# A change to a kernel

A Trainium2 kernel in Tile for eight cores. Each change is traced through the code before it is run; then its result is given, and at the end why.

## The inputs

From the reference program:

~~~python
kernel_name = 'mk_conv_preact_d2_conv_nhwc192_93ac73'
~~~

The reference program's inputs, by name, type and shape, before any split over the cores:

~~~text
x: bfloat16 [32, 56, 56, 192]
L0_conv_qkv_weight: bfloat16 [576, 192]
L0_conv_qkv_bias: bfloat16 [576]
L0_conv_proj_weight: bfloat16 [192, 192]
L0_conv_proj_bias: bfloat16 [192]
L0_conv_rel_bias_table: bfloat16 [169, 6]
L1_conv_Wv: bfloat16 [192, 192]
L1_conv_Wa: bfloat16 [192, 486]
L1_conv_ba: bfloat16 [486]
L1_conv_Wp: bfloat16 [192, 192]
L1_conv_bp: bfloat16 [192]
~~~

## The kernel

This version passes the check below. Parts that the changes do not touch are left out, as marked.

~~~python
from contextlib import nullcontext
import numpy as np
import ml_dtypes
import concourse.bass as bass
from concourse import mybir
from concourse.libnrt import PhysicalAddress
from concourse.replica_groups import get_dma_mask_from_physical
BF = mybir.dt.bfloat16
F32 = mybir.dt.float32
ALU = mybir.AluOpType
ACTF = mybir.ActivationFunctionType
AX = mybir.AxisListType
NIMG = 4
HW = 56
T = HW * HW
C = 192
SC = 32 ** -0.5
PIT = 60
PP = 58
# ... lines 20 to 55 left out
def _ap(t, dims, off=0, p0=0):
    base = t.ap
    return bass.AP(t.tensor, t.offset + p0 * base[0][0] + off, dims)
def _compute(tc, ins, loc, nimg=NIMG, exchange=None):
    nc = tc.nc
    PE, DVE, ACT, POOL, SP = nc.tensor, nc.vector, nc.scalar, nc.gpsimd, nc.sync
    x = ins["x"].rearrange("b h w c -> b (h w) c")
    cs = {k: nc.inline_tensor(v, name="k_" + k) for k, v in _consts().items()}
    adram = nc.dram_tensor("adram", [nimg * 784, 1026], BF)
    with tc.sbuf_pool(name="res", bufs=1) as res, tc.sbuf_pool(name="w3", bufs=2) as w3:
        xT1 = res.tile([128, nimg, T], BF, name="xT1")
        xT2 = res.tile([128, nimg, T], BF, name="xT2")
        ident = res.tile([128, 128], BF, name="ident")
        gn = res.tile([128, 512], F32, name="gn")
        abd = [res.tile([128, 16, 756], BF, name=f"abd{i}") for i in range(2)]
        c0cm = tc.sbuf_pool(name="c0", bufs=1)
        c0 = c0cm.__enter__()
        wT1 = c0.tile([128, 576], BF, name="wT1")
# ... lines 74 to 165 stand in the diff
                DVE.bn_aggr(out=ag[64:128, 1, :], in_=st[64:128, 1])
                m2 = stp.tile([128, 2, 1], F32, name="m2")
                DVE.tensor_tensor(out=m2[:], in0=ag[:, :, 0:1], in1=ag[:, :, 0:1], op=ALU.mult)
                DVE.tensor_tensor(out=ag[:, :, 1:2], in0=ag[:, :, 1:2], in1=m2[:], op=ALU.add)
                hold.append(m2)
            def final1():
                ps = psp.tile([128, 512], F32, name=psp_name(psp))
                PE.matmul(ps[:, 0:2], gn[:, 0:128], ag[:, 0, :], start=True, stop=False)
                PE.matmul(ps[:, 0:2], gn[:, 128:256], ag[:, 1, :], start=False, stop=True)
                PE.matmul(ps[:, 2:4], gn[:, 256:384], ag[:, 0, :], start=True, stop=False)
                PE.matmul(ps[:, 2:4], gn[:, 384:512], ag[:, 1, :], start=False, stop=True)
                hold.append(ps)
            def final2():
                m2, ps = hold
                mv = stp.tile([128, 2, 2], F32, name="mv")
                DVE.tensor_copy(mv[:].rearrange("p a b -> p (a b)"), ps[:, 0:4])
# ... lines 182 to 191 stand in the diff
                DVE.tensor_scalar(out=y.bitcast(I32), in0=vr[:].bitcast(I32), scalar1=1, scalar2=None,
                                  op0=ALU.logical_shift_right)
# ... lines 194 to 207 stand in the diff
        xp2s = [res.tile([128, 57, PP], BF, name=f"xp2_{i}") for i in range(2)]
        pl1s = [res.tile([128, 784], BF, name=f"pl1_{i}") for i in range(2)]
        pl2s = [res.tile([128, 784], BF, name=f"pl2_{i}") for i in range(2)]
        ptmp = res.tile([128, 14, 56], F32, name="ptmp")
        gn2 = {b: [res.tile([128, 2, 2], F32, name=f"gn2_{b}")] for b in range(nimg)}
        def prep_stats(b, psp):
            return gn_pieces(w3, psp, xT1[:, b, :], xT2[:, b, :], gn2[b])
        def prep_norm(b):
            xp1, xp2, pl1, pl2 = xp1s[b % 2], xp2s[b % 2], pl1s[b % 2], pl2s[b % 2]
            r = gn2[b]
            out = []
            def norm(j, h):
                sb, xp, xt = r[0], (xp1, xp2)[j], (xT1, xT2)[j]
# ... lines 221 to 235 stand in the diff
            hold = []
            def first():
                L = psp.tile([128, 512], F32, name=psp_name(psp))
                hold.append(L)
                Lo = L[0:112, 0:486]
                PE.matmul(Lo, pl1[:, 112 * g:112 * g + 112], wa1[:], start=True, stop=False, skip_group_check=True)
                PE.matmul(Lo, pl2[:, 112 * g:112 * g + 112], wa2[:], start=False, stop=False, skip_group_check=True)
                nm = w3.tile([128, 54], BF, name="nm")
                hold.append(nm)
                DVE.tensor_reduce(out=nm[0:112], in_=Lo.rearrange("p (q h) -> p h q", q=9), axis=AX.X, op=ALU.max,
                                  negate=True)
            def second():
                L, nm = hold
                Lo = L[0:112, 0:486]
                PE.matmul(Lo, ident[0:112, 0:112], _ap(nm[:], [[54, 112], [0, 9], [1, 54]]), start=False, stop=True,
                          skip_group_check=True)
# ... lines 252 to 263 left out
                rb = w3.tile([128, 54], F32, name="rb")
# ... lines 265 to 273 left out
        def weights_all(b, psp):
            return [weights(b, g, psp) for g in range(7)]
        def begin(f):
            if isinstance(f, tuple):
                f[0]()
                return list(f[1:])
            f()
            return []
        def run_all(fs):
            for f in fs:
                for g in begin(f):
                    g()
        As = {}
        def abd_load(b, g0, g1):
            k = 2 if g0 == 4 else (b + (g0 == 2)) % 2
            A = abd[k]
            nt = 8 * (g1 - g0)
            for n in range(0, 14, 2):
                off = (b * 784 + 112 * g0 + n) * 1026
                src = bass.AP(adram[:, :].tensor, off, [[108, 18], [14 * 1026, nt], [1, 108]])
                SP.dma_start(out=A[9 * n:9 * n + 18, 0:nt, 54 * n:54 * n + 108], in_=src)
            for g in range(g0, g1):
                As[(b, g)] = (A, 8 * (g - g0), (16, 16, 8)[k] * 756)
        NCH = nimg * 8
        zall = res.tile([128, NCH * 24], F32, name="zall")
        ENG = {mybir.EngineType.PE, mybir.EngineType.DVE, mybir.EngineType.Activation, mybir.EngineType.Pool}
        def layer0(safe):
            tag = "s" if safe else "f"
            with (
                tc.sbuf_pool(name="a1" + tag, bufs=1) as a1,
                tc.sbuf_pool(name="a2" + tag, bufs=2) as a2,
                tc.psum_pool(name="psA" + tag, bufs=1) as psA,
                tc.psum_pool(name="psO" + tag, bufs=2) as psO,
                tc.psum_pool(name="psM" + tag, bufs=3) as psM,
            ):
                NB = 2
                pnames[id(psO)] = "O"
                xns = [[a1.tile([128, T + 16], BF, name=f"xn{j}_{i}") for j in range(2)] for i in range(2)]
# ... lines 312 to 317 stand in the diff
                    DVE.memset(t[:, :, 392:408], 0.0)
                for t in vts:
                    DVE.memset(t[:, :, :, 32:33], 1.0)
# ... lines 321 to 343 stand in the diff
                            xr = a2.tile([128, 192], BF, name="xr")
                            SP.dma_start(out=xr[0:112], in_=x[b, 112 * t:112 * t + 112, :])
                            for j, xt in enumerate((xT1, xT2)):
                                ps = psM.tile([128, 512], F32, name="mm")
                                PE.matmul(ps[:, 0:112], xr[0:112, 64 * j:64 * j + 128], ident[0:112, 0:112], start=True, stop=True)
                                DVE.tensor_copy(xt[:, b, 112 * t:112 * t + 112], ps[:, 0:112])
                    biasT = a1.tile([128, 6, 49], BF, name="biasT")
                    DVE.memset(biasT[:], 0.0)
                    ps = psM.tile([128, 512], F32, name="mm")
                    for p0 in (0, 64):
                        for h in range(6):
# ... lines 355 to 413 stand in the diff
                    first = True
                    for j in range(3):
                        st = True
                        if bia is not None:
                            PE.matmul(S[:, j, 0:392], ident[:], _ap(bia[:], [[294, 128], [49, 2], [0, 4], [1, 49]], 98 * j),
                                      start=True, stop=False, skip_group_check=True)
                            st = False
                        if wi == 7:
                            PE.matmul(S[:, j, 0:392], ident[:], _ap(msk[:], [[245, 128], [0, 2], [1, 196]]),
                                      start=st, stop=False, skip_group_check=True)
                        else:
                            o = S[:, j, 0:392].rearrange("p (a e) -> p a e", a=2)[:, :, 147:196]
                            PE.matmul(o, ident[:], _ap(msk[:], [[245, 128], [0, 2], [1, 49]], 196),
                                      start=st, stop=False, skip_group_check=True)
                    for pr in range(4):
                        for hh in range(2):
                            for r in range(3):
                                for par in range(2):
                                    c0 = 49 * (2 * pr + par)
# ... lines 433 to 446 left out
                def scores(ch):
                    P = Ps[ch % NB]
                    mx = None
                    if safe:
                        S = psA.tile([128, 3, 512], F32, name="S")
                        qk_mms(S, ch, 0, 2, biasT)
                        mx = a2.tile([128, 24], BF, name="mx")
                        DVE.tensor_reduce(out=mx[:].rearrange("p (j e) -> p j e", j=3),
                                          in_=S[:, :, 0:392].rearrange("p j (e n) -> p j e n", n=49),
                                          axis=AX.X, op=ALU.max, negate=True)
                    S = psA.tile([128, 3, 512], F32, name="S")
                    qk_mms(S, ch, 2, 0, bias if safe else None, mx)
                    ACT.activation(P[:, 0:1176].rearrange("p (j e) -> p j e", j=3), S[:, :, 0:392], ACTF.Exp)
                    if not safe:
                        pv = P[:, 0:1176].rearrange("p (h k n) -> p h k n", h=6, k=4)
                        POOL.tensor_tensor(out=pv, in0=pv, in1=_ap(expB[:], [[294, 128], [49, 6], [0, 4], [1, 49]]), op=ALU.mult)
# ... lines 463 to 465 left out
                    on = a2.tile([128, 4, 192], BF, name="on")
                    for hc in range(2):
                        O = psO.tile([128, 512], F32, name="O")
# ... lines 469 to 483 left out
                def transp(ch):
                    on = ons.pop(ch)
                    ot = []
                    for j in range(2):
                        ps = psM.tile([128, 512], F32, name="mm")
                        for pr in range(4):
                            PE.matmul(ps[:, 98 * pr:98 * pr + 98], on[:, pr, 64 * j:64 * j + 128], sel[:], start=True, stop=True)
                        o = a2.tile([128, 392], BF, name=f"o{j}")
                        ACT.activation(o[:], ps[:, 0:392], ACTF.Copy)
                        ot.append(o)
                    ots[ch] = ot
                def proj(ch):
                    b, wi = divmod(ch, 8)
                    ot = ots.pop(ch)
                    v1, v2 = (o[:].rearrange("p (w r c) -> p r w c", w=8, r=7) for o in ot)
                    for (l1, l2, dst, sl, j) in ((pT1[:, 0:128], pT2[:, 0:128], xT1, slice(0, 128), 0),
                                                 (pT1b[:], pT2b[:], xT2, slice(64, 128), 1)):
                        ps = psM.tile([128, 512], F32, name="mm")
                        po = ps[:, 0:392]
                        PE.matmul(po, l1, v1, start=True, stop=False)
                        PE.matmul(po, l2, v2, start=False, stop=True)
                        pv = po.rearrange("p (r c) -> p r c", r=7)
                        img = dst[sl, b, :].rearrange("p (r c) -> p r c", r=56)
                        rows = [(0, 7, 7 * wi + 3)] if wi < 7 else [(0, 4, 52), (4, 7, 0)]
                        for (ra, rb, u) in rows:
                            for (ca, cb, uc) in ((0, 53, 3), (53, 56, 0)):
# ... lines 510 to 587 stand in the diff
            tc.sbuf_pool(name="b2", bufs=2) as b2,
            tc.sbuf_pool(name="b3", bufs=3) as b3,
            tc.sbuf_pool(name="b4", bufs=4) as b4,
            tc.psum_pool(name="psY", bufs=2) as psY,
            tc.psum_pool(name="psN", bufs=4) as psN,
        ):
            pnames[id(psN)] = "mm"
            abd.append(b1.tile([128, 8, 756], BF, name="abd2"))
            for k in range(4):
                POOL.memset(abd[2][:].rearrange("p a b -> p (a b)").bitcast(F32)[:, 756 * k:756 * k + 756], 0.0)
            ys2s = [b1.tile([128, 448], BF, name=f"ys2_{i}") for i in range(2)]
            for t in ys2s:
# ... lines 600 to 618 left out
                vp = psN.tile([128, 512], F32, name="mm")
# ... lines 620 to 665 left out
                ps = psN.tile([128, 512], F32, name="mm")
# ... lines 667 to 685 left out
            def send_exchange():
                if sends and exchange is not None:
                    b, g, ob = sends.pop(0)
                    opened[7 * b + g](ob)
            rows = [(b, i) for b in range(nimg) for i in range(28)]
            with tc.manual_schedule(engines=ENG | {mybir.EngineType.SP}):
                im2col(*rows[0])
                im2col(*rows[1])
                values(*rows[0])
                tail, late = [], {}
                for t, (b, i) in enumerate(rows):
                    g, ii = divmod(i, 4)
# ... lines 698 to 705 stand in the diff
                            *st, fin = prep_stats(b + 2, psN)
                            for k, f in enumerate(st):
                                todo[(4, 5, 6, 7, 8, 9, 10)[k]] = (f, ())
                            todo[12] = (fin[0], tuple((1 + j, f) for j, f in enumerate(fin[1:])))
                    if i == 0 and b:
                        abd_load(b, 2, 4)
                    if i == 2:
                        abd_load(b, 4, 5)
                    if i == 9:
                        abd_load(b, 5, 7)
                    if i == 24 and b + 1 < nimg:
                        abd_load(b + 1, 0, 2)
# ... lines 718 to 748 left out
def kernel(tc, ins, outs):
# ... lines 750 to 760 left out
    def exchange(b, g, land):
        p0, n = 448 * g * C, 768
        block = tc.collective(replica_groups=[list(range(8))], shared_outs=[land], sems=1, alternate_barrier_sems=True)
# ... lines 764 to 779 left out
~~~

## The check

Each version is built for the chip and then run in the instruction-level simulator with its race detector on. The run must end, and the outputs must be finite and agree with the reference within bounds. A version can fail by a data race, a semaphore race, a deadlock, NaN or inf, wrong values, a read of memory that it has not written, or a refusal by the build. The simulator fills memory that was never written with NaN and refuses most reads of bytes that still belong to an earlier tile. Tile gives a tile its slot at its first write; tiles of one tag take their slots in the order in which the code first writes them, while other ready work may be reordered; a deadlock over slots is found when the kernel is built.

## Change 1, to the kernel above

~~~diff
--- before.py
+++ after.py
@@ -74,92 +74,97 @@
         wT2 = c0.tile([128, 576], BF, name="wT2")
         pT1 = c0.tile([128, 192], BF, name="pT1")
         pT2 = c0.tile([128, 192], BF, name="pT2")
-        SP.dma_start_transpose(out=xT1[:, 0, :], in_=x[0, :, 0:128])
-        SP.dma_start_transpose(out=xT2[:, 0, :], in_=x[0, :, 64:192])
-        SP.dma_start_transpose(out=wT1[:], in_=ins["L0_conv_qkv_weight"][:, 0:128])
-        SP.dma_start_transpose(out=wT2[:], in_=ins["L0_conv_qkv_weight"][:, 64:192])
-        SP.dma_start_transpose(out=pT1[:], in_=ins["L0_conv_proj_weight"][:, 0:128])
-        SP.dma_start_transpose(out=pT2[:], in_=ins["L0_conv_proj_weight"][:, 64:192])
-        for b in range(1, nimg):
-            SP.dma_start_transpose(out=xT1[:, b, :], in_=x[b, :, 0:128])
-            SP.dma_start_transpose(out=xT2[:, b, :], in_=x[b, :, 64:192])
-        ACT.dma_start(out=gn[:], in_=cs["gn"][:, :])
-        ACT.dma_start(out=ident[:], in_=cs["ident"][:, :])
-        POOL.memset(wT2[0:64, :], 0.0)
-        POOL.memset(pT2[0:64, :], 0.0)
         pT1b = c0.tile([128, 128], BF, name="pT1b")
         pT2b = c0.tile([128, 128], BF, name="pT2b")
-        POOL.memset(pT1b[:], 0.0)
-        POOL.memset(pT2b[:], 0.0)
-        POOL.tensor_copy(pT1b[:, 64:128], pT1[:, 128:192])
-        POOL.tensor_copy(pT2b[64:128, 64:128], pT2[64:128, 128:192])
         sel = c0.tile([128, 98], BF, name="sel")
-        POOL.dma_start(out=sel[:], in_=cs["sel"][:, :])
         msk = c0.tile([128, 245], BF, name="msk")
-        POOL.dma_start(out=msk[:], in_=cs["msk"][:, :])
-        tab1 = res.tile([128, 6], BF, name="tab1")
-        tab2 = res.tile([128, 6], BF, name="tab2")
-        POOL.dma_start(out=tab1[:], in_=ins["L0_conv_rel_bias_table"][0:128, :])
-        POOL.dma_start(out=tab2[0:41], in_=ins["L0_conv_rel_bias_table"][128:169, :])
-        qb = ins["L0_conv_qkv_bias"]
-        pb = ins["L0_conv_proj_bias"]
-        bcol = res.tile([128, 8], BF, name="bcol")
-        POOL.memset(bcol[:], 0.0)
-        def col(j, src, lo, n, p0=0):
-            POOL.dma_start(out=bcol[p0:p0 + n, j:j + 1], in_=src[lo:lo + n].unsqueeze(1))
-        for j in range(4):
-            col(j, qb, 96 * j, 96)
-        col(4, qb, 384, 128)
-        col(5, qb, 512, 64, 64)
-        col(6, pb, 0, 128)
-        col(7, pb, 128, 64, 64)
+        tab1 = c0.tile([128, 6], BF, name="tab1")
+        tab2 = c0.tile([128, 6], BF, name="tab2")
+        bcol = c0.tile([128, 8], BF, name="bcol")
+        wl = c0.tile([128, 486], BF, name="wl")
+        wl2 = c0.tile([128, 486], BF, name="wl2")
         wa1 = res.tile([128, 486], BF, name="wa1")
         wa2 = res.tile([128, 486], BF, name="wa2")
         wv1 = res.tile([128, 192], BF, name="wv1")
         wv2 = res.tile([128, 192], BF, name="wv2")
         wp1 = res.tile([128, 192], BF, name="wp1")
         wp2 = res.tile([128, 192], BF, name="wp2")
-        POOL.memset(wa2[:], 0.0)
-        POOL.memset(wv2[:], 0.0)
-        POOL.memset(wp2[:], 0.0)
-        with tc.sbuf_pool(name="stg", bufs=1) as stg:
-            wl = stg.tile([128, 486], BF, name="wl")
-            wl2 = stg.tile([128, 486], BF, name="wl2")
-            Wa = ins["L1_conv_Wa"]
-            POOL.dma_start(out=wl[:], in_=Wa[0:128, :])
-            POOL.dma_start(out=wl2[64:128], in_=Wa[128:192, :])
-            POOL.dma_start(out=wl2[0:1], in_=ins["L1_conv_ba"][:].unsqueeze(0))
+        pbias = c0.tile([128, 2], F32, name="pbias")
+        bias = res.tile([128, 6, 49], BF, name="bias")
+        expB = res.tile([128, 6, 49], BF, name="expB")
+        bqk = c0.tile([128, 4], F32, name="bqk")
+        qb = ins["L0_conv_qkv_bias"]
+        pb = ins["L0_conv_proj_bias"]
+        Wa = ins["L1_conv_Wa"]
+        def load_first():
+            SP.dma_start_transpose(out=xT1[:, 0, :], in_=x[0, :, 0:128])
+            SP.dma_start_transpose(out=xT2[:, 0, :], in_=x[0, :, 64:192])
+            SP.dma_start_transpose(out=wT1[:], in_=ins["L0_conv_qkv_weight"][:, 0:128])
+            SP.dma_start_transpose(out=wT2[:], in_=ins["L0_conv_qkv_weight"][:, 64:192])
+            SP.dma_start_transpose(out=pT1[:], in_=ins["L0_conv_proj_weight"][:, 0:128])
+            SP.dma_start_transpose(out=pT2[:], in_=ins["L0_conv_proj_weight"][:, 64:192])
+            for b in range(1, nimg):
+                SP.dma_start_transpose(out=xT1[:, b, :], in_=x[b, :, 0:128])
+                SP.dma_start_transpose(out=xT2[:, b, :], in_=x[b, :, 64:192])
+            POOL.memset(bcol[:], 0.0)
+            POOL.memset(pT1b[:], 0.0)
+            POOL.memset(pT2b[:], 0.0)
+            ACT.dma_start(out=gn[:], in_=cs["gn"][:, :])
+            ACT.dma_start(out=tab1[:], in_=ins["L0_conv_rel_bias_table"][0:128, :])
+            ACT.dma_start(out=tab2[0:41], in_=ins["L0_conv_rel_bias_table"][128:169, :])
+            ACT.dma_start(out=ident[:], in_=cs["ident"][:, :])
+            ACT.dma_start(out=msk[:], in_=cs["msk"][:, :])
+            ACT.dma_start(out=sel[:], in_=cs["sel"][:, :])
+            def col(j, src, lo, n, p0=0):
+                POOL.dma_start(out=bcol[p0:p0 + n, j:j + 1], in_=src[lo:lo + n].unsqueeze(1))
+            for j in range(4):
+                col(j, qb, 96 * j, 96)
+            col(4, qb, 384, 128)
+            col(5, qb, 512, 64, 64)
+            col(6, pb, 0, 128)
+            col(7, pb, 128, 64, 64)
+            POOL.memset(bias[:], 0.0)
+            POOL.memset(wT2[0:64, :], 0.0)
+            POOL.memset(pT2[0:64, :], 0.0)
+        def load_second():
+            POOL.tensor_copy(pT1b[:, 64:128], pT1[:, 128:192])
+            POOL.tensor_copy(pT2b[64:128, 64:128], pT2[64:128, 128:192])
+            POOL.memset(wa2[:], 0.0)
+            POOL.memset(wv2[:], 0.0)
+            POOL.memset(wp2[:], 0.0)
+            SP.dma_start(out=wl[:], in_=Wa[0:128, :])
+            SP.dma_start(out=wl2[64:128], in_=Wa[128:192, :])
+            SP.dma_start(out=wl2[0:1], in_=ins["L1_conv_ba"][:].unsqueeze(0))
+            SP.dma_start(out=wv1[:], in_=ins["L1_conv_Wv"][0:128, :])
+            SP.dma_start(out=wv2[64:128], in_=ins["L1_conv_Wv"][128:192, :])
+            SP.dma_start(out=wp1[:], in_=ins["L1_conv_Wp"][0:128, :])
+            SP.dma_start(out=wp2[64:128], in_=ins["L1_conv_Wp"][128:192, :])
+            SP.dma_start(out=wp2[0:1], in_=ins["L1_conv_bp"][:].unsqueeze(0))
+        def perms():
             def perm(dst, src, mul):
                 DVE.tensor_scalar(out=dst.rearrange("p (q h) -> p q h", q=9),
                                   in0=src.rearrange("p (h q) -> p q h", q=9),
                                   scalar1=mul, scalar2=None, op0=ALU.mult)
-            perm(wa1[:], wl[:], 0.25)
-            perm(wa2[64:128], wl2[64:128], 0.25)
-            perm(wa2[0:1], wl2[0:1], 1.0)
-        POOL.dma_start(out=wv1[:], in_=ins["L1_conv_Wv"][0:128, :])
-        POOL.dma_start(out=wv2[64:128], in_=ins["L1_conv_Wv"][128:192, :])
-        POOL.dma_start(out=wp1[:], in_=ins["L1_conv_Wp"][0:128, :])
-        POOL.dma_start(out=wp2[64:128], in_=ins["L1_conv_Wp"][128:192, :])
-        POOL.dma_start(out=wp2[0:1], in_=ins["L1_conv_bp"][:].unsqueeze(0))
-        pbias = res.tile([128, 2], F32, name="pbias")
-        bias = res.tile([128, 6, 49], BF, name="bias")
-        expB = res.tile([128, 6, 49], BF, name="expB")
-        POOL.memset(bias[:], 0.0)
-        bqk = res.tile([128, 4], F32, name="bqk")
-        DVE.tensor_scalar(out=bqk[0:96, 0:2], in0=bcol[0:96, 0:2], scalar1=SC, scalar2=None, op0=ALU.mult)
-        DVE.tensor_copy(bqk[0:96, 2:4], bcol[0:96, 2:4])
+            return [lambda: perm(wa1[:], wl[:], 0.25), lambda: perm(wa2[64:128], wl2[64:128], 0.25),
+                    lambda: perm(wa2[0:1], wl2[0:1], 1.0)]
         pnames = {}
         def psp_name(psp):
             return pnames[id(psp)]
-        def gn_pieces(stp, psp, src1, src2, res_, eps=1e-5):
+        def gn_pieces(stp, psp, src1, src2, res_, eps=1e-5, E=POOL):
             st = stp.tile([128, 2, 7, 6], F32, name="bnst")
             ag = stp.tile([128, 2, 2], F32, name="bnag")
             out, hold = [], []
-            for k in range(7):
-                def f(k=k):
-                    DVE.bn_stats(out=st[:, 0, k, :], in_=src1[:, 448 * k:448 * k + 448])
-                    DVE.bn_stats(out=st[64:128, 1, k, :], in_=src2[64:128, 448 * k:448 * k + 448])
-                out.append(f)
+            def s1(k):
+                DVE.bn_stats(out=st[:, 0, k, :], in_=src1[:, 448 * k:448 * k + 448])
+            def s2(k):
+                DVE.bn_stats(out=st[64:128, 1, k, :], in_=src2[64:128, 448 * k:448 * k + 448])
+            def both(k):
+                s1(k)
+                s2(k)
+            if E is DVE:
+                out += [lambda k=k, f=f: f(k) for f in (s1, s2) for k in range(7)]
+            else:
+                out += [lambda k=k: both(k) for k in range(7)]
             def final():
                 DVE.memset(ag[0:64, 1, :], 0.0)
                 DVE.bn_aggr(out=ag[:, 0, :], in_=st[:, 0])
@@ -182,10 +187,12 @@
                 sb = res_[0] if res_ else stp.tile([128, 2, 2], F32, name="sb")
                 vr = stp.tile([128, 2, 1], F32, name="vr")
                 mean, y = mv[:, :, 0:1], sb[:, :, 0:1]
-                POOL.tensor_tensor(out=m2[:], in0=mean, in1=mean, op=ALU.mult)
-                POOL.tensor_tensor(out=vr[:], in0=mv[:, :, 1:2], in1=m2[:], op=ALU.subtract)
-                POOL.tensor_scalar(out=vr[:], in0=vr[:], scalar1=0.0, scalar2=eps, op0=ALU.max, op1=ALU.add)
+                E.tensor_tensor(out=m2[:], in0=mean, in1=mean, op=ALU.mult)
+                E.tensor_tensor(out=vr[:], in0=mv[:, :, 1:2], in1=m2[:], op=ALU.subtract)
+                E.tensor_scalar(out=vr[:], in0=vr[:], scalar1=0.0, scalar2=eps, op0=ALU.max, op1=ALU.add)
                 hold.extend([sb, vr, mean, y])
+                if not res_:
+                    res_.append(sb)
             def final3():
                 m2, _, sb, vr, mean, y = hold
                 I32 = mybir.dt.int32
@@ -194,14 +201,12 @@
                 DVE.tensor_scalar(out=y.bitcast(I32), in0=y.bitcast(I32), scalar1=-1, scalar2=0x5f3759df,
                                   op0=ALU.mult, op1=ALU.add)
                 for _ in range(3):
-                    POOL.tensor_tensor(out=m2[:], in0=y, in1=y, op=ALU.mult)
-                    POOL.tensor_tensor(out=m2[:], in0=m2[:], in1=vr[:], op=ALU.mult)
-                    POOL.tensor_scalar(out=m2[:], in0=m2[:], scalar1=-0.5, scalar2=1.5, op0=ALU.mult, op1=ALU.add)
-                    POOL.tensor_tensor(out=y, in0=y, in1=m2[:], op=ALU.mult)
-                POOL.tensor_tensor(out=m2[:], in0=mean, in1=y, op=ALU.mult)
-                POOL.tensor_scalar(out=sb[:, :, 1:2], in0=m2[:], scalar1=-1.0, scalar2=None, op0=ALU.mult)
-                if not res_:
-                    res_.append(sb)
+                    E.tensor_tensor(out=m2[:], in0=y, in1=y, op=ALU.mult)
+                    E.tensor_tensor(out=m2[:], in0=m2[:], in1=vr[:], op=ALU.mult)
+                    E.tensor_scalar(out=m2[:], in0=m2[:], scalar1=-0.5, scalar2=1.5, op0=ALU.mult, op1=ALU.add)
+                    E.tensor_tensor(out=y, in0=y, in1=m2[:], op=ALU.mult)
+                E.tensor_tensor(out=m2[:], in0=mean, in1=y, op=ALU.mult)
+                E.tensor_scalar(out=sb[:, :, 1:2], in0=m2[:], scalar1=-1.0, scalar2=None, op0=ALU.mult)
             out.append((final, final1, final2, final3))
             return out
         xp1s = [res.tile([128, 57, PP], BF, name=f"xp1_{i}") for i in range(2)]
@@ -221,15 +226,18 @@
                 img = xt[:, b, :].rearrange("p (r c) -> p r c", r=56)[:, 28 * h:28 * h + 28]
                 DVE.tensor_scalar(out=xp[:, 1 + 28 * h:29 + 28 * h, 2:58], in0=img, scalar1=sb[:, j, 0:1],
                                   scalar2=sb[:, j, 1:2], op0=ALU.mult, op1=ALU.add)
-            def pool(j, h):
+            def pool(j, h, step):
                 xp, pl, sl = ((xp1, pl1, slice(0, 128)), (xp2, pl2, slice(64, 128)))[j]
                 t = ptmp[sl]
-                POOL.tensor_tensor(out=t, in0=xp[sl, 1 + 28 * h:29 + 28 * h:2, 2:58],
-                                   in1=xp[sl, 2 + 28 * h:29 + 28 * h:2, 2:58], op=ALU.add)
+                if step == 0:
+                    POOL.tensor_tensor(out=t, in0=xp[sl, 1 + 28 * h:29 + 28 * h:2, 2:58],
+                                       in1=xp[sl, 2 + 28 * h:29 + 28 * h:2, 2:58], op=ALU.add)
+                    return
                 POOL.tensor_tensor(out=pl[sl, 392 * h:392 * h + 392].rearrange("p (i j) -> p i j", i=14),
                                    in0=t[:, :, 0:56:2], in1=t[:, :, 1:56:2], op=ALU.add)
             for h in range(2):
-                out += [(lambda j=j, h=h: norm(j, h), lambda j=j, h=h: pool(j, h)) for j in range(2)]
+                out += [[lambda j=j, h=h: norm(j, h)] + [lambda j=j, h=h, k=k: pool(j, h, k) for k in range(2)]
+                        for j in range(2)]
             return out
         def weights(b, g, psp):
             pl1, pl2 = pl1s[b % 2], pl2s[b % 2]
@@ -312,6 +320,38 @@
                 qks = [a1.tile([96, 4, 408], BF, name=f"qk_{i}") for i in range(NB)]
                 vts = [a1.tile([128, 4, 6, 33], BF, name=f"vt_{i}") for i in range(3)]
                 Ps = [a1.tile([128, 1192], BF, name=f"P_{i}") for i in range(NB)]
+                def gn_apply(b, E=POOL):
+                    r = []
+                    *stats, fin = gn_pieces(a2, psO, xT1[:, b, :], xT2[:, b, :], r, E=E)
+                    xns_ = xns[b % 2]
+                    ps_, is_ = T + 16, nimg * T
+                    def norm(E, j, o, i):
+                        sb = r[0]
+                        if E is ACT:
+                            ACT.activation(_ap(xns_[j][:], *o), _ap((xT1, xT2)[j][:, b, :], *i), ACTF.Identity,
+                                           scale=sb[:, j, 0:1], bias=sb[:, j, 1:2])
+                        else:
+                            E.tensor_scalar(out=_ap(xns_[j][:], *o), in0=_ap((xT1, xT2)[j][:, b, :], *i),
+                                            scalar1=sb[:, j, 0:1], scalar2=sb[:, j, 1:2], op0=ALU.mult, op1=ALU.add)
+                    def wrap(Es):
+                        for j in range(2):
+                            norm(Es[j], j, ([[ps_, 128], [392, 7], [7, 7], [1, 4]], 343),
+                                 ([[is_, 128], [392, 7], [56, 7], [1, 4]], 56 * 3 + 52))
+                            norm(Es[j], j, ([[ps_, 128], [392, 7], [7, 7], [1, 3]], 343 + 4),
+                                 ([[is_, 128], [392, 7], [56, 7], [1, 3]], 56 * 3))
+                    def row(wi, Es):
+                        for j in range(2):
+                            for (ra, rb, u) in ([(0, 7, 7 * wi + 3)] if wi < 7 else [(0, 4, 52), (4, 7, 0)]):
+                                n = rb - ra
+                                norm(Es[j], j, ([[ps_, 128], [7, n], [49, 7], [1, 7]], 392 * wi + 7 * ra),
+                                     ([[is_, 128], [56, n], [7, 7], [1, 7]], 56 * u + 3))
+                                if wi == 7:
+                                    norm(Es[j], j, ([[ps_, 128], [7, n], [1, 4]], 392 * wi + 343 + 7 * ra),
+                                         ([[is_, 128], [56, n], [1, 4]], 56 * u + 52))
+                                    norm(Es[j], j, ([[ps_, 128], [7, n], [1, 3]], 392 * wi + 343 + 7 * ra + 4),
+                                         ([[is_, 128], [56, n], [1, 3]], 56 * u))
+                    return stats, fin, wrap, [lambda Es=(ACT, POOL), wi=wi: row(wi, Es) for wi in range(8)]
+                gn0 = gn_apply(0, DVE)
                 for t in xns[0] + xns[1]:
                     DVE.memset(t[:, T:], 0.0)
                 for t in qks:
@@ -321,23 +361,33 @@
                 for t in Ps:
                     DVE.memset(t[:, 1176:1192], 1.0)
                 if not safe:
+                    load_first()
                     oh1, oh2 = (t[:, 0:2401] for t in xns[1])
                     ACT.dma_start(out=oh1, in_=cs["oh1"][:, :])
                     ACT.dma_start(out=oh2[0:41], in_=cs["oh2"][:, :])
+                    load_second()
+                    for f in gn0[0]:
+                        f()
+                    gn0[1][0]()
+                    DVE.tensor_scalar(out=bqk[0:96, 0:2], in0=bcol[0:96, 0:2], scalar1=SC, scalar2=None, op0=ALU.mult)
+                    DVE.tensor_copy(bqk[0:96, 2:4], bcol[0:96, 2:4])
+                    for f in gn0[1][1:]:
+                        f()
                     bps = psM.tile([128, 512], F32, name="mm")
                     for n in range(49):
                         PE.matmul(bps[0:49, 6 * n:6 * n + 6], oh1[:, 49 * n:49 * n + 49], tab1[:], start=True, stop=False)
                         PE.matmul(bps[0:49, 6 * n:6 * n + 6], oh2[0:41, 49 * n:49 * n + 49], tab2[0:41], start=False, stop=True)
-                    bview = bps[0:49, 0:294].rearrange("p (n a j) -> p j a n", a=2, j=3)
-                    for p0 in (0, 64):
-                        DVE.tensor_copy(bias[p0:p0 + 49].rearrange("p (j a) n -> p j a n", a=2), bview)
-                    ACT.activation(expB[:], bias[:], ACTF.Exp)
                     pps = psM.tile([128, 512], F32, name="mm")
                     PE.matmul(pps[:, 0:1], pT1[:, 0:128], bcol[:, 4:5], start=True, stop=False)
                     PE.matmul(pps[:, 0:1], pT2[:, 0:128], bcol[:, 5:6], start=False, stop=True)
                     PE.matmul(pps[:, 1:2], pT1b[:], bcol[:, 4:5], start=True, stop=False)
                     PE.matmul(pps[:, 1:2], pT2b[:], bcol[:, 5:6], start=False, stop=True)
-                    DVE.tensor_tensor(out=pbias[:], in0=pps[:, 0:2], in1=bcol[:, 6:8], op=ALU.add)
+                    def setup():
+                        bview = bps[0:49, 0:294].rearrange("p (n a j) -> p j a n", a=2, j=3)
+                        for p0 in (0, 64):
+                            DVE.tensor_copy(bias[p0:p0 + 49].rearrange("p (j a) n -> p j a n", a=2), bview)
+                        DVE.tensor_tensor(out=pbias[:], in0=pps[:, 0:2], in1=bcol[:, 6:8], op=ALU.add)
+                        ACT.activation(expB[:], bias[:], ACTF.Exp)
                 else:
                     for b in range(nimg):
                         for t in range(28):
@@ -355,59 +405,39 @@
                             PE.matmul(ps[p0:p0 + 49, 49 * h:49 * h + 49], bias[p0:p0 + 49, h, :],
                                       ident[p0:p0 + 49, p0:p0 + 49], start=True, stop=True)
                         DVE.tensor_copy(biasT[p0:p0 + 49], ps[p0:p0 + 49, 0:294].rearrange("p (h n) -> p h n", h=6))
-                def gn_apply(b):
-                    r = []
-                    out = gn_pieces(a2, psO, xT1[:, b, :], xT2[:, b, :], r)
-                    xn1, xn2 = xns[b % 2]
-                    ps_, is_ = T + 16, nimg * T
-                    def rowpiece(wi):
-                        sb = r[0]
-                        for j, (xn, xt, E) in enumerate(((xn1, xT1, DVE), (xn2, xT2, POOL))):
-                            def norm(o, i):
-                                E.tensor_scalar(out=o, in0=i, scalar1=sb[:, j, 0:1], scalar2=sb[:, j, 1:2],
-                                                op0=ALU.mult, op1=ALU.add)
-                            o0, i0 = xn[:], xt[:, b, :]
-                            for (ra, rb, u) in ([(0, 7, 7 * wi + 3)] if wi < 7 else [(0, 4, 52), (4, 7, 0)]):
-                                n = rb - ra
-                                norm(_ap(o0, [[ps_, 128], [7, n], [49, 7], [1, 7]], 392 * wi + 7 * ra),
-                                     _ap(i0, [[is_, 128], [56, n], [7, 7], [1, 7]], 56 * u + 3))
-                                if wi == 7:
-                                    norm(_ap(o0, [[ps_, 128], [7, n], [1, 4]], 392 * wi + 343 + 7 * ra),
-                                         _ap(i0, [[is_, 128], [56, n], [1, 4]], 56 * u + 52))
-                                    norm(_ap(o0, [[ps_, 128], [7, n], [1, 3]], 392 * wi + 343 + 7 * ra + 4),
-                                         _ap(i0, [[is_, 128], [56, n], [1, 3]], 56 * u))
-                            if wi == 0:
-                                norm(_ap(o0, [[ps_, 128], [392, 7], [7, 7], [1, 4]], 343),
-                                     _ap(i0, [[is_, 128], [392, 7], [56, 7], [1, 4]], 56 * 3 + 52))
-                                norm(_ap(o0, [[ps_, 128], [392, 7], [7, 7], [1, 3]], 343 + 4),
-                                     _ap(i0, [[is_, 128], [392, 7], [56, 7], [1, 3]], 56 * 3))
-                    return out + [lambda wi=wi: rowpiece(wi) for wi in range(8)]
-                def front_qk(ch):
+                    for f in gn0[0] + list(gn0[1]):
+                        f()
+                    def setup():
+                        pass
+                def front_qk(ch, js):
                     b, wi = divmod(ch, 8)
                     xn1, xn2 = xns[b % 2]
                     r1 = xn1[:, 392 * wi:392 * wi + 392]
                     r2 = xn2[:, 392 * wi:392 * wi + 392]
                     qk = qks[ch % NB]
-                    for j in range(4):
+                    for j in js:
                         ps = psM.tile([128, 512], F32, name="mm")
                         PE.matmul(ps[0:96, 0:392], wT1[:, 96 * j:96 * j + 96], r1, start=True, stop=False)
                         PE.matmul(ps[0:96, 0:392], wT2[:, 96 * j:96 * j + 96], r2, start=False, stop=True)
                         ACT.activation(qk[:, j, 0:392], ps[0:96, 0:392], ACTF.Identity, bias=bqk[0:96, j:j + 1],
                                        scale=SC if j < 2 else 1.0)
-                def front_v(ch):
+                def front(ch):
+                    for hp in range(2):
+                        front_qk(ch, (2 * hp, 2 * hp + 1))
+                        front_v(ch, hp)
+                def front_v(ch, hp):
                     b, wi = divmod(ch, 8)
                     xn1, xn2 = xns[b % 2]
                     vt = vts[ch % 3]
-                    for hp in range(2):
-                        ps = psM.tile([128, 512], F32, name="mm")
-                        for k in range(2):
-                            for par in range(2):
-                                o = ps[64 * par:64 * par + 64, 192 * k:192 * k + 192]
-                                w0 = 392 * wi + 49 * (4 * hp + 2 * k + par)
-                                PE.matmul(o, xn1[:, w0:w0 + 64], wT1[:, 384:576], start=True, stop=False, skip_group_check=True)
-                                PE.matmul(o, xn2[:, w0:w0 + 64], wT2[:, 384:576], start=False, stop=True, skip_group_check=True)
-                        DVE.tensor_copy(vt[:, 2 * hp:2 * hp + 2, :, 0:32],
-                                        ps[:, 0:384].rearrange("p (k h e) -> p k h e", k=2, h=6))
+                    ps = psM.tile([128, 512], F32, name="mm")
+                    for k in range(2):
+                        for par in range(2):
+                            o = ps[64 * par:64 * par + 64, 192 * k:192 * k + 192]
+                            w0 = 392 * wi + 49 * (4 * hp + 2 * k + par)
+                            PE.matmul(o, xn1[:, w0:w0 + 64], wT1[:, 384:576], start=True, stop=False, skip_group_check=True)
+                            PE.matmul(o, xn2[:, w0:w0 + 64], wT2[:, 384:576], start=False, stop=True, skip_group_check=True)
+                    DVE.tensor_copy(vt[:, 2 * hp:2 * hp + 2, :, 0:32],
+                                    ps[:, 0:384].rearrange("p (k h e) -> p k h e", k=2, h=6))
                 def qk_mms(S, ch, a, c, bia, extra=None):
                     wi = ch % 8
                     qk = qks[ch % NB]
@@ -510,78 +540,123 @@
                                 d = img[:, u:u + rb - ra, uc:uc + cb - ca]
                                 DVE.scalar_tensor_tensor(out=d, in0=pv[sl, ra:rb, ca:cb], scalar=pbias[sl, j:j + 1],
                                                          in1=d, op0=ALU.add, op1=ALU.add)
-                run_all(gn_apply(0))
-                todo = [f for b in range(1, nimg) for f in gn_apply(b)]
-                last = prep_stats(0, psO) + prep_norm(0) + prep_stats(1 % nimg, psO) + weights_all(0, psO)
-                front_qk(0)
-                front_v(0)
-                with tc.manual_schedule(engines={mybir.EngineType.PE}):
-                    late = []
-                    for ch in range(NCH + 1):
-                        for f in late:
-                            f()
-                        later, late = [], []
-                        if ch < NCH:
-                            scores(ch)
-                        if ch > 0:
-                            av(ch - 1)
-                        if ch < NCH:
-                            for _ in range(2 + ch % 2):
-                                if todo:
-                                    later = begin(todo.pop(0))
-                                elif last and ch > 8 and not safe:
-                                    later = begin(last.pop(0))
-                                if later:
-                                    break
-                        if ch + 1 < NCH:
-                            front_qk(ch + 1)
-                        if ch > 0:
-                            transp(ch - 1)
-                        if ch + 1 < NCH:
-                            front_v(ch + 1)
-                        if ch > 0:
-                            proj(ch - 1)
-                        if later:
-                            later[0]()
-                            late = later[1:]
-                    run_all(todo + last)
-                for gs in ((0, 2), (2, 4)):
-                    abd_load(0, *gs)
-        for t in xp1s + xp2s:
-            POOL.memset(t[:, 0, :], 0.0)
-            POOL.memset(t[:, :, 0:2], 0.0)
-        for t in pl2s:
-            POOL.memset(t[0:64, :], 0.0)
-            POOL.memset(t[0:1, :], 1.0)
-        for a in abd:
-            az = a[:].rearrange("p a b -> p (a b)").bitcast(F32)
-            for k in range(a.shape[1] // 2):
-                POOL.memset(az[:, 756 * k:756 * k + 756], 0.0)
-        for b in range(nimg):
-            for k in range(2):
-                SP.dma_start(out=adram[784 * b + 392 * k:784 * b + 392 * k + 392, :].flatten().rearrange("(p f) -> p f", p=112),
-                             in_=abd[k][0:112].rearrange("p a b -> p (a b)")[:, 0:3591])
-        layer0(False)
-        fr = res.tile([128, 4], F32, name="fr")
-        DVE.tensor_reduce(out=fr[:, 0:1], in_=zall[:], axis=AX.X, op=ALU.max)
-        DVE.tensor_reduce(out=fr[:, 1:2], in_=zall[:], axis=AX.X, op=ALU.min)
-        DVE.tensor_reduce(out=fr[:, 2:3], in_=bias[:], axis=AX.XY, op=ALU.max)
-        DVE.tensor_reduce(out=fr[:, 3:4], in_=bias[:], axis=AX.XY, op=ALU.min)
-        fk = res.tile([128, 4], F32, name="fk")
-        for j, (lim, op) in enumerate(((1e30, ALU.is_le), (1e-30, ALU.is_ge), (40.0, ALU.is_le), (-40.0, ALU.is_ge))):
-            DVE.tensor_scalar(out=fk[:, j:j + 1], in0=fr[:, j:j + 1], scalar1=lim, scalar2=None, op0=op)
+                plan, after = {}, {}
+                def put(ch, f, *later):
+                    plan.setdefault(ch, []).append(f)
+                    for d, g in later:
+                        after.setdefault(ch + d, []).append(g)
+                def put_stats(chs, stats, fin):
+                    for ch, f in zip(chs, stats):
+                        put(ch, f)
+                    put(chs[-1], fin[0], (1, fin[1]), (1, fin[2]), (2, fin[3]))
+                for wi in range(2, 8):
+                    put(wi - 2, gn0[3][wi])
+                for b, chs in zip(range(1, nimg), ((0, 0, 1, 1, 2, 2, 3), (4, 5, 6, 7, 8, 9, 10), (12, 13, 14, 15, 16, 17, 18))):
+                    stats, fin, wrap, rows_ = gn_apply(b)
+                    put_stats(chs, stats, fin)
+                    put(8 * b - 3, lambda wrap=wrap: wrap((ACT, POOL)))
+                    for wi in range(8):
+                        put(8 * b - 2 + wi, rows_[wi])
+                last = []
+                if not safe:
+                    clear = clears()
+                    for k in range(len(clear)):
+                        put(k, clear[k])
+                    for k, f in enumerate(perms()):
+                        put((11, 12, 15)[k], f)
+                    put(17, prefill)
+                    if nimg == NIMG:
+                        *stats, fin = prep_stats(0, psO)
+                        put_stats((9, 10, 11, 12, 13, 14, 15), stats, fin)
+                        pools = []
+                        for ch, (f, p0, p1) in zip((17, 18, 18, 19), prep_norm(0)):
+                            put(ch, f)
+                            pools += [p0, p1]
+                        for k, f in enumerate(pools):
+                            put(18 + k - (k > 6), f)
+                        *stats, fin = prep_stats(1, psO)
+                        put_stats((19, 20, 20, 21, 22, 24, 26), stats, fin)
+                        for ch, (f, g, h) in zip((22, 23, 24, 25, 26, 27, 28), weights_all(0, psO)):
+                            put(ch, f, (1, g), (2, h))
+                        put(28, lambda: abd_load(0, 0, 2))
+                        put(30, lambda: abd_load(0, 2, 4))
+                if safe or nimg != NIMG:
+                    last = prep_stats(0, psO) + [tuple(t) for t in prep_norm(0)] + prep_stats(1 % nimg, psO) + weights_all(0, psO)
+                    last += [lambda: abd_load(0, 0, 2), lambda: abd_load(0, 2, 4)]
+                gn0[3][0]()
+                gn0[2]((DVE, DVE))
+                front(0)
+                gn0[3][1]()
+                setup()
+                for ch in range(NCH + 1):
+                    for f in after.get(ch, []):
+                        f()
+                    if ch < NCH:
+                        scores(ch)
+                    if ch > 0:
+                        av(ch - 1)
+                    if ch == NCH - 1 and not safe:
+                        ranges(0, 24 * ch - 24)
+                    if ch == NCH and not safe:
+                        ranges(1, 24 * ch)
+                        flags(psO)
+                    if ch + 1 < NCH:
+                        front(ch + 1)
+                    if ch > 0:
+                        transp(ch - 1)
+                    work = plan.get(ch, [])
+                    for f in work[:1]:
+                        f()
+                    if ch > 0:
+                        proj(ch - 1)
+                    for f in work[1:]:
+                        f()
+                run_all(last)
+        def clears():
+            def pads():
+                for t in xp1s + xp2s:
+                    POOL.memset(t[:, 0, :], 0.0)
+                    POOL.memset(t[:, :, 0:2], 0.0)
+            out = [pads]
+            for t in pl2s:
+                def f(t=t):
+                    POOL.memset(t[0:64, :], 0.0)
+                    POOL.memset(t[0:1, :], 1.0)
+                out.append(f)
+            az = [a[:].rearrange("p a b -> p (a b)").bitcast(F32) for a in abd[:2]]
+            return out + [lambda a=a, k=k: POOL.memset(a[:, 864 * k:864 * k + 864], 0.0) for a in az for k in range(7)]
+        def prefill():
+            for b in range(nimg):
+                for k in range(2):
+                    SP.dma_start(out=adram[784 * b + 392 * k:784 * b + 392 * k + 392, :].flatten().rearrange("(p f) -> p f", p=112),
+                                 in_=abd[k][0:112].rearrange("p a b -> p (a b)")[:, 0:3591])
+        fr = res.tile([128, 6], F32, name="fr")
+        fk = res.tile([128, 6], F32, name="fk")
         flag = res.tile([1, 1], mybir.dt.int32, name="flag")
         fone = res.tile([128, 1], F32, name="fone")
         fsum = res.tile([128, 1], F32, name="fsum")
-        DVE.memset(fone[:], 1.0)
-        DVE.tensor_reduce(out=fsum[:], in_=fk[:], axis=AX.X, op=ALU.add)
-        with tc.psum_pool(name="psF", bufs=1) as psF:
-            fp = psF.tile([128, 1], F32, name="fp")
-            PE.matmul(fp[0:1, :], fsum[:], fone[:], start=True, stop=True)
-            DVE.tensor_scalar(out=flag[:], in0=fp[0:1, :], scalar1=511.5, scalar2=None, op0=ALU.is_lt)
+        def ranges(k, hi, lo=[0]):
+            z = zall[:, lo[0] if k else 0:hi]
+            lo[0] = hi
+            DVE.tensor_reduce(out=fr[:, 2 * k:2 * k + 1], in_=z, axis=AX.X, op=ALU.max)
+            DVE.tensor_reduce(out=fr[:, 2 * k + 1:2 * k + 2], in_=z, axis=AX.X, op=ALU.min)
+            if k == 0:
+                DVE.memset(fone[:], 1.0)
+                DVE.tensor_reduce(out=fr[:, 4:5], in_=bias[:], axis=AX.XY, op=ALU.max)
+                DVE.tensor_reduce(out=fr[:, 5:6], in_=bias[:], axis=AX.XY, op=ALU.min)
+        def flags(psp):
+            for j, (lim, op) in enumerate(((1e30, ALU.is_le), (1e-30, ALU.is_ge)) * 2 + ((40.0, ALU.is_le), (-40.0, ALU.is_ge))):
+                DVE.tensor_scalar(out=fk[:, j:j + 1], in0=fr[:, j:j + 1], scalar1=lim, scalar2=None, op0=op)
+            DVE.tensor_reduce(out=fsum[:], in_=fk[:], axis=AX.X, op=ALU.add)
+            fp = psp.tile([128, 512], F32, name="O")
+            PE.matmul(fp[0:1, 0:1], fsum[:], fone[:], start=True, stop=True)
+            DVE.tensor_scalar(out=flag[:], in0=fp[0:1, 0:1], scalar1=767.5, scalar2=None, op0=ALU.is_lt)
+        with tc.manual_schedule(engines=ENG | {mybir.EngineType.SP}):
+            layer0(False)
         _, (unsafe,) = nc.values_load_multi_w_load_instructions(flag[0:1, 0:1], min_val=0, max_val=1)
         with tc.If(unsafe > 0):
-            layer0(True)
+            with tc.manual_schedule(engines={mybir.EngineType.PE}):
+                layer0(True)
         c0cm.__exit__(None, None, None)
         with (
             tc.sbuf_pool(name="b1", bufs=1) as b1,
@@ -698,8 +773,8 @@
                     if i == 0:
                         todo = {}
                         if b + 1 < nimg:
-                            for k, (f, h) in enumerate(prep_norm(b + 1)):
-                                todo[k] = (f, ((2 + k, h),))
+                            for k, (f, p0, p1) in enumerate(prep_norm(b + 1)):
+                                todo[k] = (f, ((2 + k, p0), (3 + k, p1)))
                             for k, (f, h, l) in enumerate(weights_all(b + 1, psN)):
                                 todo[11 + 2 * k - k // 6] = (f, ((1, h), (4, l)))
                         if b + 2 < nimg:
~~~

### Trace

1. Hunks in order.
- Hunk 1 wraps the loads in `load_first`, `load_second` and `perms`, and moves `tab1`, `tab2`, `bcol`, `wl`, `wl2`, `pbias` and `bqk` into pool `c0`. `gn_pieces` gains `E`.
- Hunks 2 and 3 put the group-norm arithmetic on `E`. `res_.append(sb)` moves from `final3` to `final2`.
- Hunk 4 splits `pool` into two steps, and `prep_norm` now yields lists of three.
- Hunks 5 and 6 give a new `gn_apply` returning stats, fin, wrap and rows. `setup` is deferred, `front_qk` takes `js`, and `front_v` takes `hp`.
- Hunk 7 replaces the lists with `plan`/`after`, adds `clears`, `prefill`, `ranges` and `flags`, and schedules `layer0(False)` manually on all engines.
- Hunk 8 adapts the second layer to three-part items.

2. Are the moved tiles written under the same names before use? `load_first` runs at the head of layer 0 and writes `wT1`, `bcol`, `tab1`, `ident`, `gn` and `msk`. `bqk` follows from `bcol` after `gn0[1][0]()`. `c0cm.__exit__` comes after `layer0(True)`, so the safe branch still has them. `wl` and `wl2` are loaded in `load_second`, and `perms` reads them at chunks 11, 12 and 15. The first weights item is at chunk 22. This closes.

3. Does `final2` still find its names? `hold` is `[m2, ps]` after `final1`, and `hold.extend([sb, vr, mean, y])` makes six entries, matching `m2, _, sb, vr, mean, y = hold`. `r[0]` exists after `final2`, and its data are written in `final3`. For image 1, `chs[-1]` is 3, so `final3` runs at the start of chunk 5 and `wrap` is in the plan of chunk 5. For image 2 the pair is 12 and 13, for image 3 it is 20 and 21. `sb` has two slots: image 2 writes its own at 12, after image 0's last row at chunk 5. The order holds.

4. Do `bps` and `pps`, both of tag `mm` with three slots, starve `front(0)`? They are read only in `setup()`, after `front(0)`. One slot remains for the six tiles of `front(0)`. Each is read by an ACT activation or a DVE copy that stands before `setup`'s DVE reads, so the third slot returns each time from a free pool. PE merely stalls between tiles; no cycle shows here.

5. What does `front(0)` read of `xns[0]`? The old code ran `run_all(gn_apply(0))`, all eight rows, before `front_qk(0)`. The new order is `gn0[3][0]()`, `gn0[2]((DVE, DVE))`, `front(0)`, `gn0[3][1]()`.

Writers before `front(0)`, per partition:
- `DVE.memset(t[:, T:], 0.0)` covers 3136..3151.
- `row(0)` has offset 0 and dims `[7,7],[49,7],[1,7]`: windows 0 to 6, elements 0..342.
- `wrap` has offsets 343 and 347 with `[392,7],[7,7]`: 343..391, 735..783, and so on to 2695..2743.

Together that is 0..391, then nothing until 735.

The reader is `w0 = 392 * wi + 49 * (4 * hp + 2 * k + par)` with `xn1[:, w0:w0 + 64]`. Trips with `wi = 0`:
- `hp=0,k=0,par=0`: 0..63, written.
- `hp=1,k=0,par=0`: w0 = 196, 196..259, written.
- `hp=1,k=1,par=0`: w0 = 294, 294..357, written.
- `hp=1,k=1,par=1`: w0 = 343, 343..406. Elements 392..406 are window 0 of row 1.

Row 1 writes them at offset `392 * 1`, in `gn0[3][1]()`, which comes after `front(0)` in program order. Tile's dependencies follow that order, so the later write cannot supply the earlier read.

6. Could anything else have filled 392..406 of `xns[0]`? The one-hot tables go into `xns[1]` (`oh1, oh2 = (t[:, 0:2401] for t in xns[1])`). All printed memsets on `xns[0]` start at `T`. Pool `a1` opens above `res`, `w3` and `c0`, which are still open, and no earlier scoped pool stands before it in the printed lines, so the bytes are untouched memory that the simulator holds as NaN. Question closed against the change.

7. Does the read matter? The 64 columns are the stationary operand, so columns 49..63 become output partitions 64+49..64+63 of `ps`. The Trainium skill's TensorE page gives the product as `lhsT.T @ rhs`, so the bad columns fill whole output rows. `DVE.tensor_copy(vt[:, 2 * hp:2 * hp + 2, :, 0:32], ps[:, 0:384]...)` takes all 128 partitions into `vts[0]`. Whether the AV contraction takes rows 113..127 stands in lines left out. The matmul read itself is already of unwritten bytes, whatever follows. The 16 zeroed elements at `T:` serve exactly this overrun for the last window of row 7.

8. Does it recur? `front(ch+1)` stands before the work of `ch`. At `ch=0`, `front(1)` overruns into row 2 (784..798), planned at chunk 0 after `front(1)`: unwritten again. At `ch=7`, `front(8)` reads 392..406 of `xns[1]`, while image 1's row 1 is planned at chunk 7, afterwards. `xns[1][0]` holds one-hot values there, finite, but `xns[1][1]` was loaded only in partitions `0:41`, so partitions 41..127 are unwritten. Row 7 ends in the zeroed pad and is safe. For image 2 the old values of image 0 lie there, finite.

9. Remaining places. `clears` gives 1+2+14 = 17 items at chunks 0..16, each abd slice 864 floats, 7 × 864 = 6048 = 16 × 756 / 2; `prefill` at 17 follows. Image 0 statistics start at 9, after `proj(7)` at chunk 8. Pool steps lie at 18..24 in `ptmp` order, p0 then p1. The weights item g=0 at 22 needs the first half, done at 21; g=3 at 25 needs part of the second half, done at 24. `abd_load(0, 0, 2)` at 28 follows the third parts at 24 and 25.

10. In `after[27]` the list is fin1, fin2, then the third part of g=3 and the second part of g=4. `fin1` takes an `O` slot while g=4's L is live; whether g=3's third part still reads its L stands in lines left out, so no finding is made there. `flags` sums 6 × 128 = 768 against 767.5, and the ranges 0:720 and 720:768 cover `zall`. Nothing more is found.

11. Weighing: the overrun into row 1 in `front(0)` is certain on every schedule and comes before the first score. It is a read of never-written SBUF; NaN in later values would be its consequence. The forecast is that the run stops on, or is failed for, that unwritten read. The remaining doubt is whether it is reported as NaN, or whether the extra rows are never consumed.

Verdict before the run: it reads memory that it has not written, or goes out of bounds (chance of passing: 12 in 100).

### Result

The version read memory that it had not written, or went out of bounds.

~~~text
concourse.bass_interp.WorkerFailure: Worker process crashed during simulation: 1 (exit code 1), 2 (exit code 1), 3 (exit code 1), 4 (exit code 1), 5 (exit code 1), 6 (exit code 1), 7 (exit code 1), 8 (exit code 1)
Worker 1 raised RuntimeError: Attempt to read data for sbuf tensor xn0_0_168 (id: 54) accessed memory that's partially uninitialized
(The other workers' errors are in this exception's `raised`, and on stderr.)
~~~

## Trying a fix

Step 5 found this, and step 8 its repeats: `xn0_0_168` is `xns[0][0]`, unwritten at 392..406 when `front(0)` reads them. Every row head in `xns` needs finite filler; nine 16-element runs at pitch 392 supply it, keeping the deferred rows and including the pad at `T`.

~~~diff
--- before.py
+++ after.py
@@ -354,5 +354,5 @@
                 gn0 = gn_apply(0, DVE)
                 for t in xns[0] + xns[1]:
-                    DVE.memset(t[:, T:], 0.0)
+                    DVE.memset(_ap(t[:], [[T + 16, 128], [392, 9], [1, 16]]), 0.0)
                 for t in qks:
                     DVE.memset(t[:, :, 392:408], 0.0)
~~~

The runs start at 0, 392, ..., 3136 and the last ends at 3152, the tile's width, so every 15-element overrun reads zeros, one-hot values or normalised data, in all 128 partitions of both pairs. Later rows and the one-hot loads overwrite the filler under tracked dependencies. The likely consumer of the extra rows already tolerated arbitrary neighbours. What remains is a second fault in the chunk plan, such as a race or wrong values, that the early stop hid. Chance of passing: 77 in 100.

The patched version passed the check.

The run confirms the filler: the reads are defined and the values pass, though the version was not run on a chip. It cures the fault and keeps the deferred rows. "Every row head in `xns` needs finite filler" is too wide: no overrun reaches row 0's head, and `oh1` already fills the heads of `xns[1][0]` up to row 6. The one-hot loads now wait for the `xns[1]` memsets, whose bytes they overwrite. The "likely consumer" rests on lines left out.

## Why change 1 failed

The rule comes from the check: a plain matmul may not read SBUF never written, even by columns that only pad an operand to 64. In the starting kernel `run_all(gn_apply(0))` wrote all eight rows before `front_qk(0)`.

A chip would compute with leftover bytes in `vt` partitions 113..127. Whether these reach an output depends on AV lines not printed, so harm is unclear; not run.

The trace in hindsight. The forecast was right. Step 5 decided it, and step 6 ruled out another writer. Step 1 miscounts the hunks: the diff has nine, so `front_qk` and `front_v` change in hunk 7, `plan`/`after` come in hunk 8 and the second layer in hunk 9; the forecast does not rest on this. Step 8 foresaw the recurrence at `front(1)` and `front(8)`, but the failing run stopped too early to show it, and the patched version fills those places too. Step 7 left the use of rows 113..127 to lines not printed, and neither result settles it. Step 10 left open whether `fin1` and the weights items compete for an `O` slot. The failing version already got through its build to simulation, and the patched version, which keeps that order, passed.

To carry over. When a full producer pass is split into row pieces interleaved with consumers, compute the last element each consumer slice reads, overrun included (here `w0:w0 + 64` over windows of 49), and check that the piece owning it is issued earlier, or that filler stands there, for every chunk, those at an image boundary included.
